# A change to a kernel

A Trainium2 kernel in Tile for eight cores. Each change is traced through the code before it is run; then its result is given, and at the end why.

## The inputs

From the reference program:

~~~python
kernel_name = 'mk_hybrid_d1_jaxref_r4_bd9baf'
~~~

The reference program's inputs, by name, type and shape, before any split over the cores:

~~~text
L0_attn_a_inputs_q: bfloat16 [4, 2048, 256]
L0_attn_a_Wq: bfloat16 [256, 256]
L0_attn_a_bq: bfloat16 [256]
L0_attn_a_Wk: bfloat16 [256, 256]
L0_attn_a_bk: bfloat16 [256]
L0_attn_a_Wv: bfloat16 [256, 256]
L0_attn_a_bv: bfloat16 [256]
L0_attn_a_Wo: bfloat16 [256, 256]
L0_attn_a_bo: bfloat16 [256]
L0_attn_b_qw: bfloat16 [256, 256]
L0_attn_b_qb: bfloat16 [256]
L0_attn_b_kw: bfloat16 [256, 256]
L0_attn_b_vw: bfloat16 [256, 256]
L0_attn_b_vb: bfloat16 [256]
L0_attn_b_ow: bfloat16 [256, 256]
L0_attn_b_ob: bfloat16 [256]
L0_attn_b_lna_w: bfloat16 [256]
L0_attn_b_lnb_w: bfloat16 [256]
L0_attn_b_lnc_w: bfloat16 [16]
L0_attn_b_lnd_w: bfloat16 [16]
L0_attn_b_lqw: bfloat16 [16, 16]
L0_attn_b_lqb: bfloat16 [16]
L0_attn_b_lkw: bfloat16 [16, 16]
L0_attn_b_lkb: bfloat16 [16]
L0_attn_b_lvw: bfloat16 [16, 16]
L0_attn_b_lvb: bfloat16 [16]
L0_ffn_Ws1: bfloat16 [256, 128]
L0_ffn_Ws2: bfloat16 [128, 256]
L0_ffn_W1: bfloat16 [8, 256, 128]
L0_ffn_W2: bfloat16 [8, 128, 256]
L0_ffn_Wr: bfloat16 [256, 8]
~~~

## The kernel

This version passes the check below. Parts that the changes do not touch are left out, as marked.

~~~python
import numpy as np
from concourse import mybir, bass
from concourse.libnrt import PhysicalAddress, get_dma_mask_from_physical, logical_to_physical_core_id
from concourse.kernels.custom_comms.operand import DstId, remote_transfer
BF = mybir.dt.bfloat16
F32 = mybir.dt.float32
AF = mybir.ActivationFunctionType
OP = mybir.AluOpType
AX = mybir.AxisListType
ET = mybir.EngineType
LN_EPS = 1e-5
P = "L0_attn_a_"
Q = "L0_attn_b_"
R = "L0_ffn_"
def input_shard_spec():
    return {}
def consts():
    c = np.zeros((128, 816), np.float32)
    c[:, 0:128] = np.eye(128)
    for p in range(128):
        h = p // 16
        c[p, 128 + 16 * h:128 + 16 * h + 16] = 1.0
        c[p, 256 + h] = 1.0
        c[p, 264] = 1.0
    for h in range(8):
        c[0:16, 272 + 16 * h:272 + 16 * h + 16] = np.eye(16) - 1.0 / 16
        c[0:16, 400 + 16 * h:400 + 16 * h + 16] = np.eye(16)
    for r in range(8):
        c[:, 528 + r] = 1.0 - (r % 2)
    for q in range(128):
        c[q, 544 + q % 16] = 1.0
    c[:, 560:688] = np.eye(128) - 1.0 / 256
    c[:, 688:816] = -1.0 / 256
    return c
def route(arm, dst_rank):
    me = arm.logical % 8
    lg = arm.logical - me + dst_rank
    ps = arm.pa.phys
    pd = logical_to_physical_core_id(lg, arm.node_id_4, trn_type="TRN2") if arm.node_id_4 is not None else None
    pa = PhysicalAddress.from_phys(pd)
    mask = get_dma_mask_from_physical(ps, pd)
    return DstId(rid=arm.pa.rid, pnc=pa.pnc), mask
LOGIT_MAX = 7.0
DIFF_SUM = 22000.0
EARLY = 2
BNS = ((0, 0), (0, 1))
DIRECT = ((0, 0), (0, 1))
HACT = ()
POOLQ = ()
OFFS = (0, 2, 5, 8, 11)
def kernel(tc, ins, outs):
    nc = tc.nc
    ve, sc, pe, gp, sy = nc.vector, nc.scalar, nc.tensor, nc.gpsimd, nc.sync
    x = ins[P + "inputs_q"][:, :, :].rearrange("b s d -> (b s) d")
    out = outs[0][:, :, :].rearrange("b s d -> (b s) d")
    ctab = nc.inline_tensor(consts(), name="ctab")
    pid = sy.partition_id()
    with tc.sbuf_pool(name="w", bufs=1) as wp, tc.sbuf_pool(name="wk", bufs=4) as wk, \
            tc.sbuf_pool(name="sp", bufs=1) as sp, tc.psum_pool(name="ps", bufs=1) as ps:
        def W(shape, name, dt=BF):
            return wp.tile(shape, dt, name=name)
        def S(shape, name, dt=F32):
            return sp.tile(shape, dt, name=name)
        sa = ps.tile([128, 512], F32, name="sa")
# ... lines 65 to 72 left out
        obb = W([128, 256], "obb")
# ... lines 74 to 84 left out
        gp.dma_start(out=cst[:], in_=ctab[:, :])
        ve.memset(zz[:], 0.0)
        nc.scalar.preload_act_table_set("natural_log_exp_and_others")
        def wsrc(n):
            return ins[n][:, :].rearrange("(a p) o -> p a o", p=128)
        def row(n):
            return ins[n][:].rearrange("(a o) -> a o", a=1)
        def colv(n):
            return ins[n][:].rearrange("(p o) -> p o", o=1)
# ... lines 94 to 106 left out
        sy.dma_start(out=xt[0][:], in_=x[bass.ds(pid * 1024, 256), :].rearrange("(t p) d -> p t d", t=2))
        for c in range(1, 4):
            sy.dma_start(out=xt[c][:], in_=x[bass.ds(pid * 1024 + c * 256, 256), :].rearrange("(p t) d -> p t d", t=2))
        sc.dma_start(out=wkv[:, :, 0:256], in_=wsrc(P + "Wk"))
        sc.dma_start(out=wkv[:, :, 256:512], in_=wsrc(P + "Wv"))
        gp.dma_start(out=bkv[0:1, 0:256], in_=row(P + "bk"))
        gp.dma_start(out=bkv[0:1, 256:512], in_=row(P + "bv"))
        gp.dma_start(out=wq[:], in_=wsrc(P + "Wq"))
        gp.dma_start(out=bq[0:1, :], in_=row(P + "bq"))
# ... lines 116 to 125 left out
        sy.dma_start(out=wo[:], in_=wsrc(P + "Wo"))
        sy.dma_start(out=bvc[:], in_=ins[P + "bv"][:].rearrange("(a p) -> p a", p=128), allow_slow_non_contiguous=True)
# ... lines 128 to 135 left out
        sy.dma_start(out=ws1, in_=wsrc(R + "Ws1"))
        sy.dma_start(out=wr, in_=wsrc(R + "Wr"))
        sy.dma_start(out=obb[:], in_=row(Q + "ob").broadcast_to([128, 256]))
        sy.dma_start(out=ws2[:], in_=ins[R + "Ws2"][:, :])
# ... lines 140 to 143 left out
        sy.dma_start(out=ow[:], in_=wsrc(Q + "ow"))
        sy.dma_start(out=ob2[0:1, :], in_=row(Q + "ob"))
        sy.dma_start(out=evf[:], in_=ctab[:, bass.ds(pid + 528, 1)], allow_slow_non_contiguous=True)
        ident = cst[:, 0:128]
# ... lines 148 to 158 left out
        PIECES = [(0, 0, 1), (1, 0, 2), (2, 0, 2), (3, 0, 2), (0, 1, 1)]
        WID = [n * 256 for k, (c, t0, n) in enumerate(PIECES)]
# ... lines 161 to 174 left out
        dfl = W([128, 1], "dfl", F32)
        rc = [W([128, 128], f"rc{k}") for k in range(2)]
        for k in range(2):
            gp.memset(rc[k][:], 0.0)
        ksE = W([128, 8, 128], "ksE")
        Eb = W([128, 64, 16], "Eb")
        itz = W([128, 2, 128], "itz")
        def run(gens):
            live = [[s, g] for s, g in gens]
            tick = 0
            while live:
                for e in list(live):
                    if e[0] <= tick:
                        try:
                            next(e[1])
                        except StopIteration:
                            live.remove(e)
                tick += 1
        def aggr_rstd(st, n, tag):
            mv = wk.tile([128, 2, 2], F32, name="mv" + tag, tag="mv" + tag)
            rs = wk.tile([128, 2], F32, name="rs" + tag, tag="rs" + tag)
            nm = wk.tile([128, 2], F32, name="nm" + tag, tag="nm" + tag)
            for t in range(n):
                ve.bn_aggr(out=mv[:, t, :], in_=st[:, t, :])
            sc.activation(rs[:, 0:n], mv[:, 0:n, 1], AF.Ln, bias=epsc[:])
            sc.activation(rs[:, 0:n], rs[:, 0:n], AF.Exp, scale=-0.5)
            ve.scalar_tensor_tensor(out=nm[:, 0:n], in0=mv[:, 0:n, 0], scalar=-1.0, in1=rs[:, 0:n], op0=OP.mult, op1=OP.mult)
            return mv, rs, nm
        Mw = W([128, 3, 128], "Mw")
        w2 = [W([128, 2, 256], f"w2{i}") for i in range(3)]
# ... lines 205 to 213 left out
        def gen_early(pool):
            U = [sa[:, 0:256], sa[:, 256:512]]
# ... lines 216 to 221 left out
            wc = pool.tile([128, 2, 136], F32, name="wc", tag="kv", bufs=4)
# ... lines 223 to 228 left out
        def gen_prep(pool):
            gp.tensor_copy(out=lwr[:], in_=lw[:].unsqueeze(2).broadcast_to([16, 3, 8, 16]))
            for i, rhs in enumerate((Ct, Ct, It)):
                pe.matmul(sa[:, 16 * i:16 * i + 16], lhsT=lwr[:, i, :, :].rearrange("p a b -> p (a b)"), rhs=rhs[:, 0:16], start=True, stop=True, skip_group_check=True)
            pe.matmul(sa[:, 48:50], lhsT=It, rhs=lncr[:], start=True, stop=True, skip_group_check=True)
            yield
            for i in range(3):
                ve.tensor_tensor(out=Mw[:, i, :].rearrange("p (a b) -> p a b", a=8), in0=sa[:, 16 * i:16 * i + 16].unsqueeze(1).broadcast_to([128, 8, 16]),
                                 in1=mask3, op=OP.mult)
            ve.tensor_copy(out=lcd1[:], in_=sa[:, 48:49])
            ve.scalar_tensor_tensor(out=lcds[:], in0=sa[:, 49:50], scalar=0.25, in1=lcd1[:], op0=OP.mult, op1=OP.mult)
            yield
            for i, w in enumerate((qw, kw, vw)):
                for ih in range(2):
                    for oh in range(2):
                        pe.matmul(sa[:, ih * 256 + oh * 128:ih * 256 + oh * 128 + 128], lhsT=w[:, oh, ih * 128:ih * 128 + 128], rhs=Mw[:, i, :],
                                  start=True, stop=True, skip_group_check=True)
                yield
                sc.copy(w2[i][:].rearrange("p a b -> p (a b)"), sa[:])
                yield
            for i, rhs in enumerate((Ct, Ct, It)):
                for h in range(2):
                    gg = sa[:, 2 * i + h:2 * i + h + 1]
                    pe.matmul(gg, lhsT=rhs, rhs=lb[:, i:i + 1], start=True, stop=i == 1, skip_group_check=True)
                    if i != 1:
                        pe.matmul(gg, lhsT=Mw[:, i, :], rhs=cols[:, 2 if i == 0 else 3, h:h + 1], start=False, stop=True, skip_group_check=True)
            yield
            ve.tensor_copy(out=bcol[:].rearrange("p a b -> p (a b)"), in_=sa[:, 0:6])
            yield
            tp = pool.tile([128, 2, 256], BF, name="tp", tag="tp", offset=0)
            for oh in range(2):
                for jh in range(2):
                    pe.transpose(tp[:, jh, oh * 128:oh * 128 + 128], ow[:, oh, jh * 128:jh * 128 + 128], ident)
            yield
            ve.tensor_copy(out=owT[:], in_=tp[:])
            ve.tensor_scalar(out=bce[:], in0=bcol[:, 2, :], scalar1=evf[:], scalar2=None, op0=OP.mult)
            yield
            for jh in range(2):
                for a in range(2):
                    pe.matmul(sa[:, jh * 137:jh * 137 + 137], lhsT=ow[:, a, jh * 128:jh * 128 + 128], rhs=wsc[:, a, :], start=a == 0, stop=a == 1, skip_group_check=True)
            yield
            sc.copy(ows[:].rearrange("p a b -> p (a b)"), sa[:, 0:274])
            yield
        with tc.collective(replica_groups=[list(range(8))], shared_outs=[theirs[:], flr[:]] + [r[:] for r in rbuf], sems=7) as tcc:
            with tc.psum_pool(name="pa", bufs=1) as pa:
                warm = pa.tile([128, 512], F32, name="warm", tag="kv", bufs=4)
                for i in range(17):
                    pe.matmul(warm[:], lhsT=zz[:, 0:128], rhs=zz[:], start=True, stop=True)
                kvacc = pa.tile([128, 2, 129], F32, name="kvacc")
                lastmm = [None]
                kvmm = [None] * 4
                def genA(c):
                    st = wk.tile([128, 2, 6], F32, name="sta", tag="sta")
                    for t in range(2):
                        ve.bn_stats(out=st[:, t, :], in_=xt[c][:, t, :])
                    yield
                    mv, rs, nm = aggr_rstd(st, 2, "a")
                    yield
                    xn = wk.tile([128, 2, 256], BF, name="xn", tag="xn")
# ... lines 288 to 293 left out
                    tp = pa.tile([128, 2, 256], BF, name="tp", tag="tp", bufs=2)
# ... lines 295 to 300 left out
                    kp, vp = (pa.tile([128, 2, 256], F32, name=nm_, tag="kv", bufs=4) for nm_ in ("kp", "vp"))
# ... lines 302 to 308 left out
                    e = wk.tile([128, 2, 256], BF, name="e", tag="e")
# ... lines 310 to 312 left out
                    kf = wk.tile([128, 2, 256], BF, name="kf", tag="kf")
# ... lines 314 to 321 left out
                def genQ(c):
                    qp = pa.tile([128, 2, 256], F32, name="qp", tag="kv", bufs=4)
# ... lines 324 to 328 left out
                    e = wk.tile([128, 2, 256], BF, name="eq", tag="eq", bufs=2)
# ... lines 330 to 343 left out
                for arm in tc.SwitchCoreId([ET.Pool], n=256):
                    me = arm.logical % 8
                    d, mask = route(arm, me ^ 1)
                    tcc.remote_dma_fused([remote_transfer(dst_ids=[d], dma_engine_mask=mask, remote_sem=tcc.sems[5].sem, src=mine[:], dst=theirs[:])])
                    tcc.wait_inc(tcc.sems[5], bin(mask).count("1"), acquire=[theirs[:]])
            with tc.psum_pool(name="pb", bufs=1, reuse_waits="tile") as pb:
                def MM(shape, name, dt=F32):
                    return pb.tile(shape, dt, name=name, tag="mm", bufs=2, offset=5 * 2048)
                wp2 = W([128, 2, 256], "wp2")
                x2 = [None] * 5
                x1s = W([128, 256], "x1s")
                nrmm = [None]
                def gen_state():
                    ve.tensor_tensor(out=kvs[:], in0=mine[:], in1=theirs[:], op=OP.add)
                    ksc = S([128, 2], "ksc")
                    ve.tensor_copy(out=ksc[:], in_=kvs[:, :, 136])
                    f = ksE[:].rearrange("p a b -> p (a b)")
                    ve.tensor_copy(out=bass.AP(f.tensor, f.offset, [list(f.ap[0]), [136 * 2, 4], [136, 2], [1, 8]]),
                                   in_=kvs[:, :, 128:136].unsqueeze(1).broadcast_to([128, 4, 2, 8]))
                    for k in range(2):
                        nr = MM([128, 128], "nr")
                        for b in range(4 * k, 4 * k + 4):
                            for h in range(2):
                                nrmm[0] = pe.matmul(nr[:], lhsT=ksE[:, 2 * (b % 4) + h, :], rhs=qf[:, h, b * 128:b * 128 + 128], start=(b % 4 == 0 and h == 0), stop=(b % 4 == 3 and h == 1))
                        if k == 0:
                            wps = MM([128, 2, 256], "wps")
                            for h in range(2):
                                pe.matmul(wps[:, h, :], lhsT=kvs[:, h, 0:128], rhs=wo[:, h, :], start=True, stop=True, skip_group_check=True)
                        yield
                        rcl = wk.tile([64, 128], F32, name="rcl", tag="rcl")
                        sc.activation(rcl[:], nr[0:64, :], AF.Ln)
                        sc.activation(rcl[:], rcl[:], AF.Exp, scale=-1.0)
                        if k == 0:
                            for h in range(2):
                                ve.scalar_tensor_tensor(out=wp2[:, h, :], in0=bvo[:, h, :], scalar=ksc[:, h:h + 1], in1=wps[:, h, :], op0=OP.mult, op1=OP.add)
                        ve.tensor_scalar(out=rc[k][0:64, :], in0=rcl[:], scalar1=1e6, scalar2=None, op0=OP.min)
                        yield
                def gen_attn(k):
                    c, t0, n = PIECES[k]
                    r = pb.tile([128, 2, 256], F32, name="xr", tag="xr", bufs=2, offset=2048)
                    rb = MM([128, 2, 256], "rb")
                    for t in range(n):
                        for h in range(2):
                            b = ((c % 2) * 2 + t0 + t) * 2 + h
                            pe.matmul(rb[:, h, t * 128:t * 128 + 128], lhsT=Eb[:, 8 * b:8 * b + 8, :].rearrange("p a b -> p (a b)"), rhs=rc[c // 2][:], start=True, stop=True, skip_group_check=True)
                    rf = r[:, 0:n, :].rearrange("p t d -> p (t d)")
                    pe.matmul(rf, lhsT=sel[:], rhs=bo2[:, 0:n * 256], start=True, stop=False, skip_group_check=True)
                    pe.matmul(rf, lhsT=ident, rhs=xt[c][:, t0:t0 + n, :].rearrange("p t d -> p (t d)"), start=False, stop=False, skip_group_check=True)
                    yield
                    qh = wk.tile([128, 2, 256], BF, name="qh", tag="qh")
                    o = c * 256 + t0 * 128
                    if k in POOLQ:
                        rbs = wk.tile([128, 2, 256], BF, name="rbs", tag="rbs", bufs=2)
                        sc.copy(rbs[:, :, 0:n * 128], rb[:, :, 0:n * 128])
                        yield
                        gp.tensor_tensor(out=qh[:, :, 0:n * 128], in0=qf[:, :, o:o + n * 128], in1=rbs[:, :, 0:n * 128], op=OP.mult)
                    else:
                        ve.tensor_tensor(out=qh[:, :, 0:n * 128], in0=qf[:, :, o:o + n * 128], in1=rb[:, :, 0:n * 128], op=OP.mult)
                    yield
                    for t in range(n):
                        for h in range(2):
                            pe.matmul(r[:, t, :], lhsT=qh[:, h, t * 128:t * 128 + 128], rhs=wp2[:, h, :], start=False, stop=h == 1, skip_group_check=True)
                    yield
                    xb = wk.tile([128, 2, 256], BF, name="xb", tag="xb")
                    sc.copy(xb[:, 0:n, :], r[:, 0:n, :])
                    xbs[k] = xb
                    yield
                xbs = [None] * 5
                def gen_ffn(k, f, xb, dst):
                    c, t0, n = PIECES[k]
                    i0 = (2 * k + f) * 2 if k < 4 else 2 * f + 1
                    tp = pb.tile([128, 2, 256], BF, name="tp", tag="tp", offset=0)
                    for t in range(n):
                        for h in range(2):
                            pe.transpose(tp[:, h, t * 128:t * 128 + 128], xb[:, t, h * 128:h * 128 + 128], ident)
                    add = xb
                    if f == 0 and k:
                        add = wk.tile([128, 2, 256], BF, name="xbo", tag="xbo")
                        ve.tensor_tensor(out=add[:, 0:n, :], in0=xb[:, 0:n, :], in1=obb[:].unsqueeze(1).broadcast_to([128, n, 256]), op=OP.add)
                    yield
                    xT = wk.tile([128, 2, 256], BF, name="xT", tag="xT")
                    sc.copy(xT[:, :, 0:n * 128], tp[:, :, 0:n * 128])
                    bns = (k, f) in BNS
                    if bns:
                        st = wk.tile([128, 2, 6], F32, name="stf", tag="stf")
                        for t in range(n):
                            ve.bn_stats(out=st[:, t, :], in_=xb[:, t, :])
                    else:
                        xq = wk.tile([128, 2, 256], BF, name="xq", tag="xq")
                        gp.tensor_tensor(out=xq[:, :, 0:n * 128], in0=xT[:, :, 0:n * 128], in1=xT[:, :, 0:n * 128], op=OP.mult)
                    yield
                    z = MM([128, 276], "z")
                    lgm = z[:, 256:256 + 9 * n].rearrange("p (t e) -> p t e", e=9)
                    for h in range(2):
# ... lines 438 to 441 left out
                    mv = wk.tile([128, 2, 2], F32, name="mvf", tag="mvf")
                    if bns:
                        for t in range(n):
                            ve.bn_aggr(out=mv[:, t, :], in_=st[:, t, :])
                    else:
                        sc.activation(mv[:, 0:n, 0], lgm[:, :, 8], AF.Square)
                    yield
                    rl = wk.tile([128, 256], BF, name="rl", tag="rl")
                    sc.activation(rl[:, 0:n * 128], z[:, 0:n * 128], AF.Relu)
                    if bns:
                        ve.tensor_scalar(out=mv[:, 0:n, 1], in0=mv[:, 0:n, 1], scalar1=LN_EPS, scalar2=None, op0=OP.add)
                        ve.reciprocal(out=r2[:, i0:i0 + n], in_=mv[:, 0:n, 1])
                    yield
                    hh = wk.tile([128, 256], BF, name="hh", tag="hh")
                    if (k, f) in HACT:
                        sc.activation(hh[:, 0:n * 128], rl[:, 0:n * 128], AF.Square)
                    else:
                        ve.tensor_tensor(out=hh[:, 0:n * 128], in0=rl[:, 0:n * 128], in1=rl[:, 0:n * 128], op=OP.mult)
                    ve.tensor_reduce(out=amx[:, i0:i0 + n], in_=lgm[:, :, 0:8], axis=AX.X, op=OP.max, apply_absolute_value=True)
                    yield
                    y = pb.tile([128, 2, 256], F32, name="y", tag="y", bufs=2, offset=3 * 2048)
                    for t in range(n):
                        pe.matmul(y[:, t, :], lhsT=hh[:, t * 128:t * 128 + 128], rhs=ws2[:], start=True, stop=True, skip_group_check=True)
                    if not bns:
                        for t in range(n):
                            for h in range(2):
                                pe.matmul(z[:, 274 + t:275 + t], lhsT=xq[:, h, t * 128:t * 128 + 128], rhs=ones[:, 0:1], start=h == 0, stop=h == 1, skip_group_check=True)
                        ve.scalar_tensor_tensor(out=mv[:, 0:n, 1], in0=z[:, 274:274 + n], scalar=1.0 / 256, in1=mv[:, 0:n, 0], op0=OP.mult, op1=OP.subtract)
                        ve.tensor_scalar(out=mv[:, 0:n, 1], in0=mv[:, 0:n, 1], scalar1=0.0, scalar2=LN_EPS, op0=OP.max, op1=OP.add)
                        ve.reciprocal(out=r2[:, i0:i0 + n], in_=mv[:, 0:n, 1])
                    yield
                    if (k, f) not in DIRECT:
                        ys = wk.tile([128, 2, 256], BF, name="ys", tag="ys", bufs=2)
                        for t in range(n):
                            sc.activation(ys[:, t, :], y[:, t, :], AF.Copy, scale=r2[:, i0 + t:i0 + t + 1])
                        yield
                        ve.tensor_tensor(out=dst[:, 0:n, :], in0=ys[:, 0:n, :], in1=add[:, 0:n, :], op=OP.add)
                        yield
                        return
                    for t in range(n):
                        ve.scalar_tensor_tensor(out=dst[:, t, :], in0=y[:, t, :], scalar=r2[:, i0 + t:i0 + t + 1], in1=add[:, t, :], op0=OP.mult, op1=OP.add)
                    yield
                zs, sp_ddb = [None], [None]
                x1o = S([128, 256], "x1o", BF)
                xTs = S([128, 2, 128], "xTs", BF)
                def gen_special():
                    r = x1s
                    gp.tensor_tensor(out=x1o[:], in0=x1s[:], in1=obb[:], op=OP.add)
                    st = S([128, 6], "st_s")
                    mv = S([128, 2], "mv_s")
                    rs2 = S([128, 1], "rs2")
                    ve.bn_stats(out=st[:], in_=r[:])
                    ve.bn_aggr(out=mv[:], in_=st[:])
                    sc.activation(rs2[:], mv[:, 1:2], AF.Ln, scale=1.0 + LN_EPS, bias=e2[:])
                    sc.activation(rs2[:], rs2[:], AF.Exp, scale=-0.5)
                    yield
                    y = S([128, 256], "y", BF)
                    ve.tensor_scalar(out=y[:], in0=r[:], scalar1=mv[:, 0:1], scalar2=rs2[:], op0=OP.subtract, op1=OP.mult)
                    yield
                    for h in range(2):
                        pe.matmul(sa[:, 224 + 16 * h:240 + 16 * h], lhsT=y[:, h * 128:h * 128 + 128], rhs=ident[:, 0:16], start=True, stop=True, skip_group_check=True)
                    yT = [S([128, 2, 16], f"yT{j}", BF) for j in range(2)]
                    for j in range(2):
# ... lines 505 to 516 left out
                    def headrstd(src, n, tag):
                        sq = S([128, n], "sq" + tag, BF)
                        ve.tensor_tensor(out=sq[:], in0=src, in1=src, op=OP.mult)
                        ss = sa[:, 64:64 + n]
                        pe.matmul(ss, lhsT=mask16, rhs=sq[:], start=True, stop=True, skip_group_check=True)
                        rr = S([128, n], "rr" + tag)
                        sc.activation(rr[:], ss, AF.Ln, scale=1.0 / 16, bias=epsc[:])
                        sc.activation(rr[:], rr[:], AF.Exp, scale=-0.5)
                        return rr
# ... lines 526 to 534 left out
                    VBD = S([128, 2, 128], "VBD", BF)
                    it0 = None
                    for it in range(2):
                        if it == 1:
# ... lines 539 to 545 left out
                            yield
                        qn = S([128, 2, 16], f"qn{it}", BF)
                        ve.tensor_tensor(out=qn[:], in0=rq.rearrange("p (a b) -> p a b", a=2), in1=q1, op=OP.mult)
                        QBD = S([128, 2, 8, 16], f"QBD{it}", BF)
# ... lines 550 to 552 left out
                        for h in range(2):
                            pe.matmul(lg[:, h, :], lhsT=QBD[:, h, :, :].rearrange("p a b -> p (a b)"), rhs=kn[:, h, :], start=True, stop=True, skip_group_check=True)
                        nmx = S([128, 2], f"nmx{it}")
                        ve.tensor_reduce(out=nmx[:], in_=lg, axis=AX.X, op=OP.max, negate=True)
                        yield
                        ee = S([128, 2, 16], f"ee{it}", BF)
                        sm = S([128, 2], f"sm{it}")
                        for h in range(2):
                            sc.activation(ee[:, h, :], lg[:, h, :], AF.Exp, bias=nmx[:, h:h + 1], accum_out=sm[:, h:h + 1])
                        if it == 0:
                            tpx = pb.tile([128, 2, 256], BF, name="tp", tag="tp", offset=0)
                            for h in range(2):
                                pe.transpose(tpx[:, h, 0:128], x1o[:, h * 128:h * 128 + 128], ident)
                            sc.copy(xTs[:], tpx[:, :, 0:128])
                        if it == 0:
                            ve.tensor_tensor(out=VBD[:], in0=vr.rearrange("p (a b) -> p a b", a=2), in1=mask16.unsqueeze(1).broadcast_to([128, 2, 128]), op=OP.mult)
                        yield
                        ve.reciprocal(out=sm[:], in_=sm[:])
                        pr = S([128, 2, 16], f"pr{it}", BF)
                        ve.tensor_tensor(out=pr[:], in0=ee[:], in1=sm[:].unsqueeze(2).broadcast_to([128, 2, 16]), op=OP.mult)
                        PBD = S([128, 2, 8, 16], f"PBD{it}", BF)
                        ve.tensor_tensor(out=PBD[:], in0=pr[:].unsqueeze(2).broadcast_to([128, 2, 8, 16]), in1=mask3.unsqueeze(1).broadcast_to([128, 2, 8, 16]), op=OP.mult)
                        yield
                        for h in range(2):
                            pe.matmul(sa[:, 224 + 16 * h:240 + 16 * h], lhsT=PBD[:, h, :, :].rearrange("p a b -> p (a b)"), rhs=R16, start=True, stop=True, skip_group_check=True)
                        if it == 1:
                            zs[0] = MM([128, 276], "z")
                            for h in range(2):
                                pe.matmul(zs[0][:, 0:128], lhsT=wsc[:, h, 0:128], rhs=xTs[:, h, :], start=h == 0, stop=False, skip_group_check=True)
                        pT = S([128, 2, 16], f"pT{it}", BF)
                        ve.tensor_copy(out=pT[:], in_=sa[:, 224:256].rearrange("p (a b) -> p a b", a=2))
                        yield
                        o = sa[:, 192:224].rearrange("p (a b) -> p a b", a=2)
                        for h in range(2):
                            pe.matmul(o[:, h, :], lhsT=VBD[:, h, :], rhs=pT[:, h, :], start=True, stop=True, skip_group_check=True)
                        if it == 1:
                            ve.scalar_tensor_tensor(out=itz[:, :, 0:16], in0=o, scalar=evf[:], in1=bce[:].unsqueeze(2).broadcast_to([128, 2, 16]), op0=OP.mult, op1=OP.add)
                        itn = S([128, 2, 16], f"it{it}", BF)
                        ve.tensor_tensor(out=itn[:], in0=o, in1=bcol[:, 2, :].unsqueeze(2).broadcast_to([128, 2, 16]), op=OP.add)
                        if it == 0:
                            it0 = itn
                        yield
# ... lines 595 to 601 left out
                def gen_tail():
                    i0 = 2
                    z, xT, x2s = zs[0], xTs, x1o
                    xo = sa[0:16, 256:512]
                    for h in range(2):
                        pe.matmul(z[:, 0:16], lhsT=ows[:, h, 0:128], rhs=itz[:, h, 0:16], start=False, stop=h == 1, skip_group_check=True)
                    for h in range(2):
                        pe.matmul(xo, lhsT=itz[:, h, 0:16], rhs=owT[:, h, :], start=h == 0, stop=h == 1, skip_group_check=True)
                    rl = wk.tile([128, 256], BF, name="rl", tag="rl")
                    sc.activation(rl[:, 0:128], z[:, 0:128], AF.Relu)
                    ve.tensor_tensor(out=x2s[0:16, :], in0=xo, in1=x2s[0:16, :], op=OP.add)
                    st = S([128, 6], "st_t")
                    ve.bn_stats(out=st[:], in_=x2s[:])
                    hh = wk.tile([128, 256], BF, name="hh", tag="hh")
                    ve.tensor_tensor(out=hh[:, 0:128], in0=rl[:, 0:128], in1=rl[:, 0:128], op=OP.mult)
                    mv = S([128, 2], "mv_t")
                    ve.bn_aggr(out=mv[:], in_=st[:])
                    ve.tensor_scalar(out=mv[:, 1:2], in0=mv[:, 1:2], scalar1=LN_EPS, scalar2=None, op0=OP.add)
                    ve.reciprocal(out=r2[:, i0:i0 + 1], in_=mv[:, 1:2])
                    y = sa[:, 0:256]
                    pe.matmul(y, lhsT=hh[:, 0:128], rhs=ws2[:], start=True, stop=True, skip_group_check=True)
                    yield
                    ve.scalar_tensor_tensor(out=fin[0][:], in0=y, scalar=r2[:, i0:i0 + 1], in1=x2s[:], op0=OP.mult, op1=OP.add)
                    yield
                    send(0)
                    lgm = z[:, 256:265]
                    for h in range(2):
                        pe.matmul(lgm, lhsT=xT[:, h, :], rhs=wsc[:, h, 128:137], start=h == 0, stop=False, skip_group_check=True)
                    for h in range(2):
                        pe.matmul(lgm[0:16, :], lhsT=itz[:, h, 0:16], rhs=ows[:, h, 128:137], start=False, stop=h == 1, skip_group_check=True)
                    ve.tensor_reduce(out=amx[:, i0:i0 + 1], in_=lgm[:, 0:8], axis=AX.X, op=OP.max, apply_absolute_value=True)
                    pe.matmul(sa[:, 256:257], lhsT=ones[:, 0:128], rhs=sp_ddb[0][:], start=True, stop=True, skip_group_check=True)
                    ve.tensor_scalar(out=dfl[:], in0=sa[:, 256:257], scalar1=DIFF_SUM / 4, scalar2=None, op0=OP.is_ge)
                    send_flags()
                    yield
                ov = out.rearrange("(r i p) d -> p r i d", r=8, i=8)
                ov2 = out.rearrange("(r c p t) d -> c p r (t d)", r=8, c=4, t=2)
                def send(k):
                    c, t0, n = PIECES[k]
                    for arm in tc.SwitchCoreId([ET.Pool, ET.SP], n=256):
                        me = arm.logical % 8
                        if me:
                            d, mask = route(arm, 0)
                            tcc.remote_dma_fused([remote_transfer(dst_ids=[d], dma_engine_mask=mask, remote_sem=tcc.sems[k].sem,
                                                                  src=fin[k][:], dst=rbuf[k][:, me, :])])
                        else:
                            m = sum(bin(get_dma_mask_from_physical(logical_to_physical_core_id(arm.logical + s, arm.node_id_4, trn_type="TRN2"), arm.pa.phys)).count("1") for s in range(1, 8))
                            tcc.wait_inc(tcc.sems[k], m, acquire=[rbuf[k][:]])
                            fk = fin[k][:, 0:n * 256].rearrange("p (t d) -> p t d", d=256)
                            if n == 2:
                                sy.dma_start(out=ov2[c, :, 0, :], in_=fin[k][:])
                                sy.dma_start(out=ov2[c, :, 1:8, :], in_=rbuf[k][:, 1:8, :])
                            else:
                                i = t0
                                sy.dma_start(out=ov[:, 0, i, :], in_=fk[:, 0, :])
                                sy.dma_start(out=ov[:, 1:8, i, :], in_=rbuf[k][:, 1:8, 0:256])
                def send_flags():
                    mx = S([128, 1], "mx")
                    am2 = S([128, 16], "am2")
                    ve.tensor_tensor(out=am2[:], in0=amx[:], in1=amx[:], op=OP.mult)
                    ve.tensor_tensor(out=am2[:], in0=am2[:], in1=r2[:], op=OP.mult)
                    ve.tensor_reduce(out=mx[:], in_=am2[:], axis=AX.X, op=OP.max)
                    ve.scalar_tensor_tensor(out=fls[:, 0:1], in0=mx[:], scalar=LOGIT_MAX * LOGIT_MAX, in1=dfl[:], op0=OP.is_ge, op1=OP.max)
                    for arm in tc.SwitchCoreId([ET.Pool], n=256):
                        me = arm.logical % 8
                        if me:
                            d, mask = route(arm, 0)
                            tcc.remote_dma_fused([remote_transfer(dst_ids=[d], dma_engine_mask=mask, remote_sem=tcc.sems[6].sem, src=fls[:], dst=flr[:, me, :])])
                        else:
                            m = sum(bin(get_dma_mask_from_physical(logical_to_physical_core_id(arm.logical + s, arm.node_id_4, trn_type="TRN2"), arm.pa.phys)).count("1") for s in range(1, 8))
                            tcc.wait_inc(tcc.sems[6], m, acquire=[flr[:]])
                            gp.tensor_copy(out=flg[:, 0:1], in_=fls[:, 0:1])
                            gp.tensor_copy(out=flg[:, 1:8], in_=flr[:, 1:8, 0])
                def gen_chunk(k):
                    n = PIECES[k][2]
                    x2[k] = wk.tile([128, 2, 256], BF, name="x2", tag="x2", bufs=5)
                    yield from gen_attn(k)
                    if k == 0:
                        yield from gen_ffn(k, 0, xbs[k], x1s[:].unsqueeze(1))
                        g = gen_special()
                        while True:
                            with tc.high_priority():
                                if next(g, 1):
                                    break
                            yield
                    else:
                        yield from gen_ffn(k, 0, xbs[k], x2[k])
                    if k == 0:
                        with tc.high_priority():
                            yield from gen_tail()
                        return
                    yield from gen_ffn(k, 1, x2[k], fin[k][:].rearrange("p (t d) -> p t d", d=256))
                    send(k)
                def late(g):
                    while nrmm[0] is None:
                        yield
                    while True:
                        with tc.issue_after(nrmm[0].ins):
                            if next(g, 1):
                                return
                        yield
                run([(0, gen_state()), (1, late(gen_prep(pb)))] + [(2 + OFFS[k], gen_chunk(k)) for k in range(5)])
        pe.matmul(sa[0:1, 0:8], lhsT=ones[:, 0:1], rhs=flg[:], start=True, stop=True, skip_group_check=True)
        ve.tensor_reduce(out=flgi[:], in_=sa[0:1, 0:8], axis=AX.X, op=OP.max)
        need = nc.values_load(flgi[:], min_val=0, max_val=128, skip_runtime_bounds_check_because="a count of at most 128 partitions")
        with tc.If(need > 0, preferred_fallthrough_block=False):
            exact(tc, ins, x, out, locals())
def exact(tc, ins, x, out, g):
    nc = tc.nc
    ve, sc, pe, gp = nc.vector, nc.scalar, nc.tensor, nc.gpsimd
    wkv, wq, wo, ws1, ws2, wr, bkv, bq, bo2, ob2, sel, ones, zz = (g[n] for n in "wkv wq wo ws1 ws2 wr bkv bq bo2 ob2 sel ones zz".split())
    epsc, neg1, e2, ident, mask16, mask3, m9, R16 = (g[n] for n in "epsc neg1 e2 ident mask16 mask3 m9 R16".split())
    w2, bcol, cols, Mw, lcds, owT = (g[n] for n in "w2 bcol cols Mw lcds owT".split())
    xd = nc.dram_tensor("exact_x", [8192, 256], F32)
    itd = nc.dram_tensor("exact_it", [3 * 512, 32], F32)
    xd, itd = xd[:, :], itd[:, :]
    with tc.sbuf_pool(name="fb", bufs=1) as fb, tc.psum_pool(name="fbp", bufs=1) as fp:
        def S(shape, name, dt=F32):
            return fb.tile(shape, dt, name="f_" + name)
        def mmt(shape, name, dt=F32):
            return fp.tile(shape, dt, name="f_" + name)
        w1e = S([128, 8, 2, 128], "w1e", BF)
        w2e = S([128, 8, 256], "w2e", BF)
        gp.dma_start(out=w1e[:].rearrange("p e a o -> p (e a) o"), in_=ins[R + "W1"][:, :, :].rearrange("e (a p) o -> p (e a) o", p=128))
        gp.dma_start(out=w2e[:], in_=ins[R + "W2"][:, :, :].rearrange("e p o -> p e o"))
        xf = S([128, 256], "xf")
        st, mv, rs = S([128, 6], "st"), S([128, 2], "mv"), S([128, 1], "rs")
        xn, xT = S([128, 256], "xn", BF), S([128, 2, 128], "xT", BF)
        tp, big, acc = mmt([128, 2, 128], "tp", BF), mmt([128, 512], "big"), mmt([128, 256], "acc")
        u, v = S([128, 512], "u", BF), S([128, 512], "v", BF)
        def transp(src):
            for h in range(2):
                pe.transpose(tp[:, h, :], src[:, h * 128:h * 128 + 128], ident)
            ve.tensor_copy(out=xT[:], in_=tp[:])
        def ln():
            ve.bn_stats(out=st[:], in_=xf[:])
            ve.bn_aggr(out=mv[:], in_=st[:])
            sc.activation(rs[:], mv[:, 1:2], AF.Ln, bias=epsc[:])
            sc.activation(rs[:], rs[:], AF.Exp, scale=-0.5)
            ve.tensor_scalar(out=xn[:], in0=xf[:], scalar1=mv[:, 0:1], scalar2=rs[:], op0=OP.subtract, op1=OP.mult)
            transp(xn)
        def phi(dst, src):
            sc.activation(u[:, 0:256], src, AF.Exp, bias=neg1[:])
            ve.scalar_tensor_tensor(out=dst, in0=u[:, 0:256], scalar=1.0, in1=src, op0=OP.min, op1=OP.max)
# ... lines 746 to 814 left out
        def v2(ap):
            return ap.rearrange("p (a b) -> p a b", a=2)
        def headrstd(src, n):
            ve.tensor_tensor(out=sqb[:, 0:n], in0=src, in1=src, op=OP.mult)
            pe.matmul(acc[:, 0:n], lhsT=mask16, rhs=sqb[:, 0:n], start=True, stop=True)
            sc.activation(rr[:, 0:n], acc[:, 0:n], AF.Ln, scale=1.0 / 16, bias=epsc[:])
            sc.activation(rr[:, 0:n], rr[:, 0:n], AF.Exp, scale=-0.5)
        def blockdiag(src):
            ve.tensor_tensor(out=BD[:], in0=v2(src).unsqueeze(2).broadcast_to([128, 2, 8, 16]), in1=mask3.unsqueeze(1).broadcast_to([128, 2, 8, 16]), op=OP.mult)
# ... lines 824 to 906 left out
~~~

## The check

Each version is built for the chip and then run in the instruction-level simulator with its race detector on. The run must end, and the outputs must be finite and agree with the reference within bounds. A version can fail by a data race, a semaphore race, a deadlock, NaN or inf, wrong values, a read of memory that it has not written, or a refusal by the build. The simulator fills memory that was never written with NaN and refuses most reads of bytes that still belong to an earlier tile. Tile gives a tile its slot at its first write; tiles of one tag take their slots in the order in which the code first writes them, while other ready work may be reordered; a deadlock over slots is found when the kernel is built.

## Change 1, to the kernel above

~~~diff
--- before.py
+++ after.py
@@ -47,10 +47,31 @@
 DIRECT = ((0, 0), (0, 1))
 HACT = ()
 POOLQ = ()
-OFFS = (0, 2, 5, 8, 11)
+PRIO = (1, 2, 3, 4, 5, 0, 1.5, 2.5)
+class Eng:
+    COST = {"D": (0.066, 0.00104), "A": (0.06, 0.00083), "P": (0.025, 0.0005), "G": (0.08, 0.002)}
+    def __init__(self, eng, name, log):
+        self.eng, self.name, self.log = eng, name, log
+    def __getattr__(self, op):
+        f = getattr(self.eng, op)
+        if op in ("dma_start", "partition_id"):
+            return f
+        def call(*a, **k):
+            o = k["out"] if "out" in k else a[0]
+            n = int(np.prod(o.shape[1:]))
+            if op == "bn_stats":
+                n = 256
+            fix, per = self.COST[self.name]
+            if self.name == "D" and op == "tensor_tensor" and o.dtype == BF and all(k[i].dtype == BF for i in ("in0", "in1")):
+                per = 0.00052
+            self.log.append((self.name, fix + per * n))
+            return f(*a, **k)
+        return call
 def kernel(tc, ins, outs):
     nc = tc.nc
-    ve, sc, pe, gp, sy = nc.vector, nc.scalar, nc.tensor, nc.gpsimd, nc.sync
+    log = []
+    ve, sc, pe, gp = (Eng(e, n, log) for e, n in ((nc.vector, "D"), (nc.scalar, "A"), (nc.tensor, "P"), (nc.gpsimd, "G")))
+    sy = nc.sync
     x = ins[P + "inputs_q"][:, :, :].rearrange("b s d -> (b s) d")
     out = outs[0][:, :, :].rearrange("b s d -> (b s) d")
     ctab = nc.inline_tensor(consts(), name="ctab")
@@ -190,6 +211,35 @@
                         except StopIteration:
                             live.remove(e)
                 tick += 1
+        freed = []
+        def run_timed(gens, tokens):
+            live = [[p, 0.0, (), g] for p, g in gens]
+            clk = dict.fromkeys("DAPG", 0.0)
+            while live:
+                now = min(clk["D"], clk["A"])
+                able = [(max([e[1]] + [sorted(tokens[w])[e[2].count(w) - 1] for w in e[2]]), e) for e in live if all(len(tokens[w]) >= e[2].count(w) for w in e[2])]
+                assert able, [(e[0], e[2]) for e in live]
+                t, e = min(able, key=lambda c: (max(c[0], now), c[1][0]))
+                for w in e[2]:
+                    tokens[w].remove(min(tokens[w]))
+                del log[:], freed[:]
+                try:
+                    e[2] = next(e[3]) or ()
+                except StopIteration:
+                    live.remove(e)
+                pend, aend, end = t, t, t
+                for n, d in log:
+                    st = max(clk[n], aend if n == "P" else pend)
+                    clk[n] = st + d
+                    if n == "P":
+                        pend = clk[n] + 0.07
+                    elif n != "G":
+                        aend = max(aend, clk[n] + 0.1)
+                    if n != "G":
+                        end = max(end, clk[n] + 0.1)
+                e[1] = end
+                for f in freed:
+                    tokens[f].append(end)
         def aggr_rstd(st, n, tag):
             mv = wk.tile([128, 2, 2], F32, name="mv" + tag, tag="mv" + tag)
             rs = wk.tile([128, 2], F32, name="rs" + tag, tag="rs" + tag)
@@ -255,12 +305,14 @@
             yield
             ve.tensor_copy(out=bcol[:].rearrange("p a b -> p (a b)"), in_=sa[:, 0:6])
             yield
+            yield ("tp",)
             tp = pool.tile([128, 2, 256], BF, name="tp", tag="tp", offset=0)
             for oh in range(2):
                 for jh in range(2):
                     pe.transpose(tp[:, jh, oh * 128:oh * 128 + 128], ow[:, oh, jh * 128:jh * 128 + 128], ident)
             yield
             ve.tensor_copy(out=owT[:], in_=tp[:])
+            freed.append("tp")
             ve.tensor_scalar(out=bce[:], in0=bcol[:, 2, :], scalar1=evf[:], scalar2=None, op0=OP.mult)
             yield
             for jh in range(2):
@@ -268,6 +320,7 @@
                     pe.matmul(sa[:, jh * 137:jh * 137 + 137], lhsT=ow[:, a, jh * 128:jh * 128 + 128], rhs=wsc[:, a, :], start=a == 0, stop=a == 1, skip_group_check=True)
             yield
             sc.copy(ows[:].rearrange("p a b -> p (a b)"), sa[:, 0:274])
+            freed.append("prep")
             yield
         with tc.collective(replica_groups=[list(range(8))], shared_outs=[theirs[:], flr[:]] + [r[:] for r in rbuf], sems=7) as tcc:
             with tc.psum_pool(name="pa", bufs=1) as pa:
@@ -360,6 +413,7 @@
                     f = ksE[:].rearrange("p a b -> p (a b)")
                     ve.tensor_copy(out=bass.AP(f.tensor, f.offset, [list(f.ap[0]), [136 * 2, 4], [136, 2], [1, 8]]),
                                    in_=kvs[:, :, 128:136].unsqueeze(1).broadcast_to([128, 4, 2, 8]))
+                    yield ("mm", "mm")
                     for k in range(2):
                         nr = MM([128, 128], "nr")
                         for b in range(4 * k, 4 * k + 4):
@@ -369,6 +423,7 @@
                             wps = MM([128, 2, 256], "wps")
                             for h in range(2):
                                 pe.matmul(wps[:, h, :], lhsT=kvs[:, h, 0:128], rhs=wo[:, h, :], start=True, stop=True, skip_group_check=True)
+                            freed.append("nr")
                         yield
                         rcl = wk.tile([64, 128], F32, name="rcl", tag="rcl")
                         sc.activation(rcl[:], nr[0:64, :], AF.Ln)
@@ -377,9 +432,12 @@
                             for h in range(2):
                                 ve.scalar_tensor_tensor(out=wp2[:, h, :], in0=bvo[:, h, :], scalar=ksc[:, h:h + 1], in1=wps[:, h, :], op0=OP.mult, op1=OP.add)
                         ve.tensor_scalar(out=rc[k][0:64, :], in0=rcl[:], scalar1=1e6, scalar2=None, op0=OP.min)
-                        yield
+                        freed.extend(["mm"] * (2 - k) + [f"rc{k}"] * 5)
+                        if k == 0:
+                            yield ("mm",)
                 def gen_attn(k):
                     c, t0, n = PIECES[k]
+                    yield ("xr", "mm", f"rc{c // 2}")
                     r = pb.tile([128, 2, 256], F32, name="xr", tag="xr", bufs=2, offset=2048)
                     rb = MM([128, 2, 256], "rb")
                     for t in range(n):
@@ -399,6 +457,7 @@
                         gp.tensor_tensor(out=qh[:, :, 0:n * 128], in0=qf[:, :, o:o + n * 128], in1=rbs[:, :, 0:n * 128], op=OP.mult)
                     else:
                         ve.tensor_tensor(out=qh[:, :, 0:n * 128], in0=qf[:, :, o:o + n * 128], in1=rb[:, :, 0:n * 128], op=OP.mult)
+                    freed.append("mm")
                     yield
                     for t in range(n):
                         for h in range(2):
@@ -407,11 +466,13 @@
                     xb = wk.tile([128, 2, 256], BF, name="xb", tag="xb")
                     sc.copy(xb[:, 0:n, :], r[:, 0:n, :])
                     xbs[k] = xb
+                    freed.append("xr")
                     yield
                 xbs = [None] * 5
                 def gen_ffn(k, f, xb, dst):
                     c, t0, n = PIECES[k]
                     i0 = (2 * k + f) * 2 if k < 4 else 2 * f + 1
+                    yield ("tp",)
                     tp = pb.tile([128, 2, 256], BF, name="tp", tag="tp", offset=0)
                     for t in range(n):
                         for h in range(2):
@@ -431,7 +492,8 @@
                     else:
                         xq = wk.tile([128, 2, 256], BF, name="xq", tag="xq")
                         gp.tensor_tensor(out=xq[:, :, 0:n * 128], in0=xT[:, :, 0:n * 128], in1=xT[:, :, 0:n * 128], op=OP.mult)
-                    yield
+                    freed.append("tp")
+                    yield ("mm",)
                     z = MM([128, 276], "z")
                     lgm = z[:, 256:256 + 9 * n].rearrange("p (t e) -> p t e", e=9)
                     for h in range(2):
@@ -458,7 +520,9 @@
                     else:
                         ve.tensor_tensor(out=hh[:, 0:n * 128], in0=rl[:, 0:n * 128], in1=rl[:, 0:n * 128], op=OP.mult)
                     ve.tensor_reduce(out=amx[:, i0:i0 + n], in_=lgm[:, :, 0:8], axis=AX.X, op=OP.max, apply_absolute_value=True)
-                    yield
+                    if bns:
+                        freed.append("mm")
+                    yield ("y",)
                     y = pb.tile([128, 2, 256], F32, name="y", tag="y", bufs=2, offset=3 * 2048)
                     for t in range(n):
                         pe.matmul(y[:, t, :], lhsT=hh[:, t * 128:t * 128 + 128], rhs=ws2[:], start=True, stop=True, skip_group_check=True)
@@ -469,24 +533,38 @@
                         ve.scalar_tensor_tensor(out=mv[:, 0:n, 1], in0=z[:, 274:274 + n], scalar=1.0 / 256, in1=mv[:, 0:n, 0], op0=OP.mult, op1=OP.subtract)
                         ve.tensor_scalar(out=mv[:, 0:n, 1], in0=mv[:, 0:n, 1], scalar1=0.0, scalar2=LN_EPS, op0=OP.max, op1=OP.add)
                         ve.reciprocal(out=r2[:, i0:i0 + n], in_=mv[:, 0:n, 1])
+                        freed.append("mm")
                     yield
                     if (k, f) not in DIRECT:
                         ys = wk.tile([128, 2, 256], BF, name="ys", tag="ys", bufs=2)
                         for t in range(n):
                             sc.activation(ys[:, t, :], y[:, t, :], AF.Copy, scale=r2[:, i0 + t:i0 + t + 1])
+                        freed.append("y")
                         yield
                         ve.tensor_tensor(out=dst[:, 0:n, :], in0=ys[:, 0:n, :], in1=add[:, 0:n, :], op=OP.add)
                         yield
                         return
                     for t in range(n):
                         ve.scalar_tensor_tensor(out=dst[:, t, :], in0=y[:, t, :], scalar=r2[:, i0 + t:i0 + t + 1], in1=add[:, t, :], op0=OP.mult, op1=OP.add)
+                    freed.append("y")
+                    if k == 0:
+                        freed.append("x1s")
                     yield
                 zs, sp_ddb = [None], [None]
                 x1o = S([128, 256], "x1o", BF)
                 xTs = S([128, 2, 128], "xTs", BF)
+                def gen_base():
+                    yield ("x1s", "tp")
+                    gp.tensor_tensor(out=x1o[:], in0=x1s[:], in1=obb[:], op=OP.add)
+                    tpx = pb.tile([128, 2, 256], BF, name="tp", tag="tp", offset=0)
+                    for h in range(2):
+                        pe.transpose(tpx[:, h, 0:128], x1o[:, h * 128:h * 128 + 128], ident)
+                    yield
+                    sc.copy(xTs[:], tpx[:, :, 0:128])
+                    freed.extend(["tp", "base"])
+                    yield
                 def gen_special():
                     r = x1s
-                    gp.tensor_tensor(out=x1o[:], in0=x1s[:], in1=obb[:], op=OP.add)
                     st = S([128, 6], "st_s")
                     mv = S([128, 2], "mv_s")
                     rs2 = S([128, 1], "rs2")
@@ -497,7 +575,7 @@
                     yield
                     y = S([128, 256], "y", BF)
                     ve.tensor_scalar(out=y[:], in0=r[:], scalar1=mv[:, 0:1], scalar2=rs2[:], op0=OP.subtract, op1=OP.mult)
-                    yield
+                    yield ("prep",)
                     for h in range(2):
                         pe.matmul(sa[:, 224 + 16 * h:240 + 16 * h], lhsT=y[:, h * 128:h * 128 + 128], rhs=ident[:, 0:16], start=True, stop=True, skip_group_check=True)
                     yT = [S([128, 2, 16], f"yT{j}", BF) for j in range(2)]
@@ -560,19 +638,15 @@
                         for h in range(2):
                             sc.activation(ee[:, h, :], lg[:, h, :], AF.Exp, bias=nmx[:, h:h + 1], accum_out=sm[:, h:h + 1])
                         if it == 0:
-                            tpx = pb.tile([128, 2, 256], BF, name="tp", tag="tp", offset=0)
-                            for h in range(2):
-                                pe.transpose(tpx[:, h, 0:128], x1o[:, h * 128:h * 128 + 128], ident)
-                            sc.copy(xTs[:], tpx[:, :, 0:128])
-                        if it == 0:
                             ve.tensor_tensor(out=VBD[:], in0=vr.rearrange("p (a b) -> p a b", a=2), in1=mask16.unsqueeze(1).broadcast_to([128, 2, 128]), op=OP.mult)
                         yield
                         ve.reciprocal(out=sm[:], in_=sm[:])
                         pr = S([128, 2, 16], f"pr{it}", BF)
                         ve.tensor_tensor(out=pr[:], in0=ee[:], in1=sm[:].unsqueeze(2).broadcast_to([128, 2, 16]), op=OP.mult)
                         PBD = S([128, 2, 8, 16], f"PBD{it}", BF)
+                        pneed = ("mm", "base") if it else None
                         ve.tensor_tensor(out=PBD[:], in0=pr[:].unsqueeze(2).broadcast_to([128, 2, 8, 16]), in1=mask3.unsqueeze(1).broadcast_to([128, 2, 8, 16]), op=OP.mult)
-                        yield
+                        yield pneed
                         for h in range(2):
                             pe.matmul(sa[:, 224 + 16 * h:240 + 16 * h], lhsT=PBD[:, h, :, :].rearrange("p a b -> p (a b)"), rhs=R16, start=True, stop=True, skip_group_check=True)
                         if it == 1:
@@ -680,27 +754,27 @@
                         yield from gen_ffn(k, 0, xbs[k], x1s[:].unsqueeze(1))
                         g = gen_special()
                         while True:
-                            with tc.high_priority():
-                                if next(g, 1):
-                                    break
-                            yield
+                            need = next(g, 0)
+                            if need == 0:
+                                break
+                            yield need
                     else:
                         yield from gen_ffn(k, 0, xbs[k], x2[k])
                     if k == 0:
-                        with tc.high_priority():
-                            yield from gen_tail()
+                        yield from gen_tail()
                         return
                     yield from gen_ffn(k, 1, x2[k], fin[k][:].rearrange("p (t d) -> p t d", d=256))
                     send(k)
                 def late(g):
-                    while nrmm[0] is None:
-                        yield
+                    yield ("nr",)
                     while True:
                         with tc.issue_after(nrmm[0].ins):
-                            if next(g, 1):
-                                return
-                        yield
-                run([(0, gen_state()), (1, late(gen_prep(pb)))] + [(2 + OFFS[k], gen_chunk(k)) for k in range(5)])
+                            need = next(g, 0)
+                        if need == 0:
+                            return
+                        yield need
+                run_timed([(PRIO[k], gen_chunk(k)) for k in range(5)] + [(PRIO[5], gen_state()), (PRIO[6], late(gen_prep(pb))), (PRIO[7], gen_base())],
+                          {"mm": [0.0] * 2, "xr": [0.0] * 2, "y": [0.0] * 2, "tp": [0.0], "nr": [], "rc0": [], "rc1": [], "x1s": [], "prep": [], "base": []})
         pe.matmul(sa[0:1, 0:8], lhsT=ones[:, 0:1], rhs=flg[:], start=True, stop=True, skip_group_check=True)
         ve.tensor_reduce(out=flgi[:], in_=sa[0:1, 0:8], axis=AX.X, op=OP.max)
         need = nc.values_load(flgi[:], min_val=0, max_val=128, skip_runtime_bounds_check_because="a count of at most 128 partitions")
~~~

### Trace

1. The hunks in diff order.
 - `OFFS` becomes `PRIO`. A class `Eng` wraps `nc.vector`, `nc.scalar`, `nc.tensor` and `nc.gpsimd`, and logs a cost per call.
 - `run_timed` joins `run`, with the list `freed` and the dict `tokens`.
 - `gen_prep`: token `tp` (bank 0), and tokens given back for `tp` and `prep`.
 - `gen_state`: two `mm` tokens, then one; gives `nr`, `mm`, `rc0`, `rc1`.
 - `gen_attn`: takes `xr`, `mm`, `rc`.
 - `gen_ffn`: takes `tp`, `mm`, `y`; gives `x1s`.
 - `gen_base` is new: `x1o` and `xTs` move out of `gen_special`, using a `tp` tile.
 - `gen_special`: needs `prep`, then `mm` and `base`.
 - `gen_chunk`, `late`: `high_priority` goes and needs are forwarded; `run_timed` replaces the last `run`.

2. Is every wrapped call legal? `o = k["out"] if "out" in k else a[0]` covers `pe.matmul(nr[:], ...)`, `sc.copy(xb[...], ...)`, `ve.memset(zz[:], 0.0)` and `pe.transpose(tp[...])`, whose destinations come first. The dtype test uses `in0` and `in1`, which every printed `tensor_tensor` passes by keyword. `return f(*a, **k)` keeps `nrmm[0].ins` working. `dma_start` returns unwrapped, and `sy` is raw. `exact` takes its engines from `nc`. The wrapper adds no instruction.

3. Do the first trips find work? All eight generators start with `e[2] = ()` and t = 0. `gen_state` (priority 0) runs first and stops at `yield ("mm", "mm")`. Clock A is still 0, so `now` is 0 and the other generators at t = 0 go next: the chunks stop at `("xr", "mm", "rc0")` or `rc1`, `late` at `("nr",)`, base at `("x1s", "tp")`. Only the state is able, with two `mm` tokens. It writes `nr` and `wps`, gives `nr`, and in the next segment reads both and gives two `mm` and five `rc0`. At equal t its priority 0 takes one `mm` for the second `nr`; chunk 0 takes the other with one `xr`. The second trip gives `2 - k` = 1 `mm` and five `rc1`.

4. Can `assert able` fire later? `mm` in attention is given back after a plain `yield`. In a non-bns FFN `mm` is held across `yield ("y",)`; a `y` holder gives `y` back after a plain `yield`. `tp` is held across one plain `yield` in the FFN, the prep and the base. The special's `("mm", "base")` is asked for while holding no token. `gen_tail` never gives its `mm` back, so one of two remains; every need after the first state step is a single `mm`, so that suffices. `x1s`, `prep` and `base` each have one giver and one taker. `rc0` has chunks 0, 1, 4 and `rc1` chunks 2, 3, against five tokens each. The queue of generators drains.

5. Does `late` end early? `need = next(g, 0)` is None or a tuple at a yield, and neither equals 0; exhaustion gives 0. The special's loop in `gen_chunk` uses the same sentinel. `nrmm[0]` is set when `nr` is given, so `.ins` exists.

6. Could real slots deadlock? Each pb tile is first written only after all accessors of an earlier occupant have been traced, since `freed` follows the last printed reader. One case differs: non-bns `z` is read by `ve.scalar_tensor_tensor(... in0=z[:, 274:274 + n] ...)` after `y`; its `freed.append("mm")` follows that read. For bns, `amx` is the last read before the give. In the pool `wk` with four buffers, `xb` has five tiles; a fifth writer waits for one whose readers need `tp`, not the fifth `xb`. `ys` with two buffers may see a third writer before the first reader is traced, but that reader needs only `ys` and `add`. Other ready work may be reordered, so neither closes a cycle. The `issue_after` edges run from the last `nr` to later prep matmuls, and `zs[0]` comes after `prep`, so no edge runs backwards.

7. Is `sa` shared safely? `gen_prep` and `gen_special` write the same columns, for example `sa[:, 0:274]` and `sa[:, 224:256]`. The special's first use of `sa` follows `yield ("prep",)`, and `prep` is given in the segment of the last prep read, `sc.copy(ows[...], sa[:, 0:274])`. Thus `owT`, `ows`, `bce`, `bcol` and `w2` are written before special and tail. The order is firmer than the old ticks.

8. Are `x1o` and `xTs` written before use? The z matmuls reading `xTs[:, h, :]` come after `("mm", "base")`; `base` is given after `sc.copy(xTs[:], ...)`. `x1o` is overwritten in `gen_tail`, which follows. `x1s` is given after the DIRECT write for k = 0, and (0, 0) is in `DIRECT`. The GpSimd add touches SBUF only, as the Trainium skill's PSUM page requires.

9. Can the sends hang? Each core traces the same order, since costs and shapes do not depend on the core. Cores 1 to 7 only send; core 0 waits per `tcc.sems[k]`, one semaphore per k. A changed order of k makes no peer wait for core 0.

10. Does `send_flags` read columns not yet written? It reads all 16 columns of `amx` and `r2`. Their writers: column 0 by chunk 0, column 2 by the tail, 1 and 3 by chunk 4, 4 to 15 by chunks 1 to 3. No token ties `send_flags` to those. Before, chunk 4 started at tick 13 and wrote its last `r2` near tick 30, and the flags came near tick 28 plus the unseen yields of the special. Now the timed loop decides.

11. Estimating that order: chunk 0 leaves its first FFN around 8 to 9 us of model time, and the special plus tail adds about 20 segments of roughly 0.3 us, so the flags fall near 14 to 15 us. The printed tensor work sums to about 17 us and ACT to about 15 us, and chunk 4 has priority 5, so its column 3 may come near or after the flags. The count cannot be closed: parts of `gen_special` are left out.

12. What follows if the flags come first? If the unprinted setup fills `amx` and `r2`, the maximum merely misses a chunk, and the outputs stay right while no logit nears 7. If not, unwritten columns are read. The allocation lines of `amx` and `r2` are left out, so this stays possible, not shown.

13. Weighing: tokens, slots, `sa` and the moved base close. The riskiest new access is the flag read of `amx` and `r2`, with no printed line forcing its order; a read of unwritten memory would be the first fault if it fails. Next riskiest is the z matmul on `xTs`, closed by `pneed = ("mm", "base") if it else None`. The forecast is a pass, with moderate confidence.

Verdict before the run: it passes the check (chance of passing: 62 in 100).

### Result

The version read memory that it had not written, or went out of bounds.

~~~text
concourse.bass_interp.WorkerFailure: Worker process crashed during simulation: 1 (exit code 1), 2 (exit code 1), 3 (exit code 1), 4 (exit code 1), 5 (exit code 1), 6 (exit code 1), 7 (exit code 1), 8 (exit code 1)
Worker 1 raised RuntimeError: Attempt to read data for sbuf tensor amx_220 (id: 62) accessed memory that's partially uninitialized
(The other workers' errors are in this exception's `raised`, and on stderr.)
~~~

## Trying a fix

Steps 10 to 12 found this fault. Worker 1's message names `amx_220`: `send_flags` reads all 16 columns of `amx` before some FFN has written its own. A repair must trace that read after every chunk's writes of `amx`; behind `run_timed`, one call covers `r2` too.

~~~diff
--- before.py
+++ after.py
@@ -707,5 +707,4 @@
                     pe.matmul(sa[:, 256:257], lhsT=ones[:, 0:128], rhs=sp_ddb[0][:], start=True, stop=True, skip_group_check=True)
                     ve.tensor_scalar(out=dfl[:], in0=sa[:, 256:257], scalar1=DIFF_SUM / 4, scalar2=None, op0=OP.is_ge)
-                    send_flags()
                     yield
                 ov = out.rearrange("(r i p) d -> p r i d", r=8, i=8)
@@ -776,4 +775,5 @@
                 run_timed([(PRIO[k], gen_chunk(k)) for k in range(5)] + [(PRIO[5], gen_state()), (PRIO[6], late(gen_prep(pb))), (PRIO[7], gen_base())],
                           {"mm": [0.0] * 2, "xr": [0.0] * 2, "y": [0.0] * 2, "tp": [0.0], "nr": [], "rc0": [], "rc1": [], "x1s": [], "prep": [], "base": []})
+                send_flags()
         pe.matmul(sa[0:1, 0:8], lhsT=ones[:, 0:1], rhs=flg[:], start=True, stop=True, skip_group_check=True)
         ve.tensor_reduce(out=flgi[:], in_=sa[0:1, 0:8], axis=AX.X, op=OP.max)
~~~

`run_timed` returns only when all eight generators are exhausted, so columns 0 to 15 of `amx` and `r2`, and `dfl`, are written in program order before the flags read them. The call stays inside the collective and uses no PSUM tile, token or new semaphore. The flag transfer now follows all five sends on every core, which adds no wait cycle. The remaining risk is a second fault in the timed order that the crash hid. Chance of passing: 87 in 100.

The patched version passed the check.

The pass confirms that no writer of `amx` or `r2` is left behind the flag read; the patched version was not run on a chip. The patch cures the fault but orders more than needed: in the traced order the flags now also follow the last chunks' final adds and `send(k)` calls, though they need neither. A token from each of chunks 1 to 4, required before `send_flags()` in `gen_tail`, would order only the writes.

## Why change 1 failed

Tile derives dependencies from the order in which code is traced, so a read traced before a column's write does not wait for it; the rule comes from Tile's dependency model. Before the change, only the ticks of `run` with `OFFS` put the writers first. By the code a chip could be harmed: the fallback decision would use stale bytes or omit a chunk's logits.

The trace in hindsight. Step 10 reached the cause: "No token ties `send_flags` to those." Steps 12 and 13 then let it go: step 13 named this read the riskiest access and still forecast a pass. Step 11 even estimated that column 3 "may come near or after the flags", yet step 12 held the fault only "possible, not shown", resting on a setup that might fill `amx`.

The printed indices argue against such a fill: the writers in step 10 cover columns 0 to 15 exactly once, so the kernel needs no initial value. An early read would be a fault even with a fill, because the guard would omit a chunk; step 12 called that harmless as long as no logit nears 7.

The token table showed the gap before the run: the other printed reads across generators are covered by tokens (`prep`, `base`, `x1s`, `rc0`, `rc1`), and the gather over all chunks got none, while chunk 4 had the largest entry in `PRIO`, 5. The pass of the patched version bears out the deadlock and slot checks of steps 3, 4 and 6.

To carry over. When a fixed trace order gives way to a computed one, list each read that gathers results from several generators and put it behind every writer, by a token from each or by a call after the whole loop, since Tile orders a read only after writes traced before it.
